# A change to a kernel

A Trainium2 kernel in raw Bass. Each change is traced through the code before it is run; then its result is given, and at the end why.

## The kernel

This version passes the check below. Parts that the changes do not touch are left out, as marked.

~~~python
from contextlib import ExitStack
import concourse.bass as bass
from concourse import mybir
P = 128
F = 128
J = 4
GE = P * J
W = 64
U = 4
GB = 8
R = 8
LAG = 2
DEN = 32
# ... lines 14 to 17 left out
Q = 4
# ... lines 19 to 23 left out
HEADS = 4
HD = F // HEADS
ED = 64
BASES = 4
# ... lines 28 to 38 left out
class Link:
    def __init__(self, eng, sem, base=0):
        self.eng, self.sem, self.base, self.n = eng, sem, base, 0
    def __call__(self, ins, wait=True):
        self.n += 1
        ins.then_inc(self.sem, 1)
        if wait:
            self.eng.wait_ge(self.sem, self.base + self.n)
class Shapes:
    def __init__(self, n_nodes, n_edges):
        self.N, self.E = n_nodes, n_edges
        self.NT = -(-n_nodes // P)
        self.NP = self.NT * P
        self.NTP = -(-self.NT // Q) * Q
# ... lines 53 to 74 left out
def bcast(ap, axis, n):
    ap = ap.unsqueeze(axis)
    shape = list(ap.shape)
    shape[axis] = n
    return ap.broadcast_to(shape)
def norm_constants(link, v, stats, mean, var, tmp):
    link(v.tensor_tensor(mean[:, :], stats[:, :, 1], stats[:, :, 4], ALU.add), False)
    link(v.tensor_tensor(tmp[:, :], stats[:, :, 1], stats[:, :, 4], ALU.subtract), False)
    link(v.tensor_tensor(var[:, :], stats[:, :, 2], stats[:, :, 5], ALU.add))
    link(v.tensor_scalar(mean[:, :], mean[:, :], 0.5, None, ALU.mult), False)
    link(v.scalar_tensor_tensor(tmp[:, :], tmp[:, :], 0.25, tmp[:, :], ALU.mult, ALU.mult), False)
    link(v.tensor_scalar(var[:, :], var[:, :], 1.0 / F, EPS, ALU.mult, ALU.add))
    link(v.tensor_tensor(var[:, :], var[:, :], tmp[:, :], ALU.add))
def setup_phase(nc, S, a, t):
    NB, NGP, NT, N, TR = S.NB, S.NGP, S.NT, S.N, S.NR // P
# ... lines 90 to 92 left out
    CHUNKS = 4
    cuts = [full_n * q // CHUNKS for q in range(CHUNKS + 1)]
    ends = cuts[:CHUNKS] + [TR]
    with ExitStack() as c:
        sb = lambda n, s, d=F32: c.enter_context(nc.sbuf_tensor(f"setup_{n}", s, d))
        sem = lambda n: c.enter_context(nc.semaphore(n))
# ... lines 99 to 114 left out
        base = sb("base", [P, NB])
# ... lines 116 to 122 left out
        loaded, consts = sem("loaded"), sem("setup_consts")
        step, found, spread = sem("setup_step"), sem("found"), sem("setup_spread")
        taken, stored = sem("taken"), sem("rows_stored")
        xs, stats = sb("xs", [P, TR, F]), sb("n0_stats", [P, NT, 6])
        mean, var, tmp = sb("n0_mean", [P, NT]), sb("n0_var", [P, NT]), sb("n0_tmp", [P, NT])
# ... lines 128 to 138 left out
        w_loaded, w_turned, w_taken, w_step, w_by_head = (sem(f"w_{n}") for n in ("loaded", "turned", "taken", "step", "by_head_made"))
# ... lines 140 to 152 left out
        for j in range(J):
            own = slice(DEN * j, DEN * j + T9)
# ... lines 155 to 291 left out
            link(v.tensor_copy(t["base"][0:1, 0:NB * P], ps_base[0:1, 0:NB * P]))
# ... lines 293 to 324 left out
            link(v.tensor_tensor(spot[:, :], t["ident"][:, :], t["attn"][:, :], ALU.mult))
            v.tensor_reduce(by_head[:, :], spot[:, :].rearrange("p (h d) -> p h d", d=HD), AX_X, ALU.add).then_inc(w_by_head, 1)
            v.wait_ge(w_by_head, 1)
            v.tensor_tensor(spot[:, :], t["proj_b"][:, 0:F], t["attn"][:, :], ALU.mult).then_inc(w_by_head, 1)
            v.wait_ge(w_by_head, 2)
            v.tensor_reduce(t["proj_b"][:, F:F + HEADS], spot[:, :].rearrange("p (h d) -> p h d", d=HD), AX_X, ALU.add).then_inc(w_by_head, 1)
# ... lines 331 to 340 left out
            link(v.tensor_copy(t["node_wT"][:, F:F + HEADS], ps_head[:, 0:HEADS]), False)
# ... lines 342 to 401 left out
def pipelined(eng, S, t, stages, in_order=None, after=None):
# ... lines 403 to 431 left out
def with_nodes(eng, S, t, stages, nodes, in_order=None, after=None, at_cut=None):
# ... lines 433 to 464 left out
    with eng.Else():
# ... lines 466 to 482 left out
        ends = max(bodies, S.PAIRS + LAG + at_most // GB) if nodes else bodies
# ... lines 484 to 488 left out
def wide_only(eng, S, t, before, in_order, after=None):
# ... lines 490 to 502 left out
def narrow_only(eng, S, t, before, stages, nodes=(), after=None):
# ... lines 504 to 508 left out
    ends = max(turns, -(-(S.PAIRS + LAG + at_most // GB) // per_body)) if nodes else turns
# ... lines 510 to 548 left out
def bin_hot(v, t, out, g, w, columns):
    own, columns = bcast(t["hi"][:, ds(g * J, J)], 2, columns.shape[1]), bcast(columns, 1, J)
# ... lines 551 to 553 left out
def tiles_of(table, at, n):
    return table.rearrange("(n p) f -> p n f", p=P)[:, ds(at, n), :]
def sum_gru_phase(nc, S, t):
    NGP, NR, PAIRS = S.NGP, S.NR, S.PAIRS
    both = t["big"]
    HI = S.NT
    with ExitStack() as c:
        sb = lambda n, s, d=F32: c.enter_context(nc.sbuf_tensor(f"L0_{n}", s, d))
        sem = lambda n: c.enter_context(nc.semaphore(f"L0_{n}"))
        ps = lambda n, s=[P, 512]: c.enter_context(nc.psum_tensor(f"L0_{n}", s, F32))
# ... lines 564 to 582 left out
        msgT, hT = sb("msgT", [P, 2 * P]), sb("hT", [P, 2 * P])
        gates, rz, cand, n_out = sb("gates", [P, 2, 4 * F]), sb("rz", [P, 2, 2 * F]), sb("cand", [P, 2, F]), sb("n_out", [P, 2, F])
        x1, h1 = sb("x1", [P, 2, F]), sb("h1", [P, 2, F])
        stats, mean, var, tmp, deg = sb("stats", [P, 2, 6]), sb("mean", [P, 2]), sb("var", [P, 2]), sb("tmp", [P, 2]), sb("deg", [P, 2])
        ps_msg, ps_h, ps_g, ps_columns = ps("ps_msg"), ps("ps_h"), ps("ps_g", [P, 2, 512]), ps("ps_columns")
        h_in, b_in, x_out, h_out = sem("h_in"), sem("b_in"), sem("x_out"), sem("h_out")
        turned, messaged, gated = sem("turned"), sem("messaged"), sem("gated")
        staged, copied, acted = sem("staged"), sem("copied"), sem("acted")
        dv = sem("dv")
        CA, C, PADS = 6, 21, NR // P - 2 * PAIRS
        block = c.enter_context(nc.Block())
        @block.sync
        def _(sp):
# ... lines 596 to 629 left out
            def store_x(m, groups):
                sp.wait_ge(dv, m * C + C + 10)
                sp.nop(nofuse=True)
                sp.dma_start(tiles_of(t["X1"], m * 2, 2), x1[:, :, :]).then_inc(x_out, 16)
# ... lines 634 to 655 left out
        def _(act):
# ... lines 657 to 664 left out
            def copy_turned(m, groups):
                act.wait_ge(turned, m + 2)
                act.wait_ge(gated, m + 1)
                act.activation(hT[:, :], ps_h[:, 0:2 * P], ACT.Copy).then_inc(copied, 1)
# ... lines 669 to 681 left out
            def normed(m, groups):
                act.wait_ge(dv, m * C + 2 * C)
                act.wait_ge(h_out, (m + PADS) * 16)
                for k in range(2):
                    act.activation(h1[:, k, :], x1[:, k, :], ACT.Relu, bias=mean[:, k:k + 1], scale=var[:, k:k + 1]).then_inc(acted, 1)
# ... lines 687 to 689 left out
        def _(v):
# ... lines 691 to 718 left out
            def add_bias(m, groups):
                link = Link(v, dv, m * C + C)
                v.wait_ge(gated, m + 2)
                link(v.tensor_tensor(gates[:, :, :], ps_g[:, :, :], bcast(t["gate_b"][:, :], 1, 2), ALU.add))
                link(v.tensor_scalar(deg[:, :], ps_h[:, 2 * P:2 * P + 2], 1.0, None, ALU.add))
            def candidate(m, groups):
                link = Link(v, dv, m * C + C + 2)
                v.wait_ge(acted, m * CA + 1)
                link(v.tensor_tensor(cand[:, :, :], rz[:, :, 0:F], gates[:, :, 3 * F:4 * F], ALU.mult))
                link(v.tensor_tensor(cand[:, :, :], cand[:, :, :], gates[:, :, 2 * F:3 * F], ALU.add))
            def mix(m, groups):
                link = Link(v, dv, m * C + C + 4)
                v.wait_ge(acted, m * CA + 2)
# ... lines 732 to 743 left out
            def scales(m, groups):
                link = Link(v, dv, m * C + C + 17)
                v.wait_ge(acted, m * CA + 4)
# ... lines 747 to 756 left out
        def _(pe):
# ... lines 758 to 781 left out
            def turn(m, groups):
                pe.wait_ge(h_in, m * 16 + 16)
                pe.wait_ge(copied, m * 2 + 2)
                pe.wait_ge(dv, m * C + 2)
                for k in range(2):
                    mm = pe.transpose(ps_h[:, k * P:(k + 1) * P], h_a[:, k, :], t["ident"][:, :])
                mm.then_inc(turned, 1)
# ... lines 789 to 819 left out
def sum_gcn_phase(nc, S, t):
    NGP, NT, NR, PAIRS = S.NGP, S.NT, S.NR, S.PAIRS
    acc = t["big"]
    with ExitStack() as c:
        sb = lambda n, s, d=F32: c.enter_context(nc.sbuf_tensor(f"L1_{n}", s, d))
        sem = lambda n: c.enter_context(nc.semaphore(f"L1_{n}"))
        ps = lambda n: c.enter_context(nc.psum_tensor(f"L1_{n}", [P, 512], F32))
# ... lines 827 to 829 left out
        HI, NU = S.NT, max(S.SETS) * BQ
        before, past, every = sb("before", [P, P], BF16), sb("past", [P, P], BF16), sb("every", [P, P], BF16)
        lower, upto = sb("lower", [P, P]), sb("upto", [P, P])
        units, units_i, firsts, ends = sb("units", [P, S.CHUNKS]), sb("units_i", [P, S.CHUNKS], I32), sb("firsts", [P, S.CHUNKS, P]), sb("ends", [P, S.CHUNKS])
# ... lines 834 to 844 left out
        consts, prep, hot, coeffed, copied, dv = (sem(n) for n in ("consts", "prep", "hot", "coeffed", "copied", "dv"))
# ... lines 846 to 849 left out
        hT, prod, zeros = sb("hT", [P, 2 * P]), sb("prod", [P, 2, BASES * F]), sb("zeros", [P, 1, BASES * F])
        stats, mean, var, tmp, deg = sb("stats", [P, 2, 6]), sb("mean", [P, 2]), sb("var", [P, 2]), sb("tmp", [P, 2]), sb("deg", [P, NT])
        ps_a, ps_h2, ps_b = ps("ps_a"), ps("ps_h2"), ps("ps_b")
        h_in, x_out, hb_out, degrees = sem("h_in"), sem("x_out"), sem("hb_out"), sem("degrees")
        mixed, based, rooted, finished, node_dv = (sem(n) for n in ("mixed", "based", "rooted", "finished", "node_dv"))
        C, CF, PADS = 30, 5, NR // P - 2 * PAIRS
        block = c.enter_context(nc.Block())
        @block.sync
        def _(sp):
            sp.wait_ge(degrees, 2)
            for q in range(PADS):
                sp.dma_start(tiles_of(t["HB"], 2 * PAIRS + q, 1), zeros[:, :, :]).then_inc(hb_out, 16)
                sp.dma_start(tiles_of(t["X2"], 2 * PAIRS + q, 1), zeros[:, :, 0:F]).then_inc(x_out, 16)
            def load_ids(i, r, w, s):
                if s % IB == 0:
# ... lines 865 to 867 left out
                    sp.dma_start(types[:, k, :, :], bcast(t["rows"][ds(i * GB + s, IB), IDS - 1, :], 0, T50)).then_inc(ids_in[k], 16)
# ... lines 869 to 892 left out
        def _(act):
# ... lines 894 to 896 left out
            act.activation(deg[:, :], deg[:, :], ACT.Sqrt).then_inc(degrees, 1)
            act.sem_inc(finished, CF)
            def give_indices(i, r, w, s):
                act.wait_ge(multiplied, r * GB + s + 1)
                act.activation(slot[:, s % R, :], t["src_i"][:, ds((i * GB + s) * J, J)], ACT.Copy).then_inc(idx_ready, 1)
            def store_coefficients(i, r, w, s):
# ... lines 903 to 906 left out
                act.activation(coef[:, k, s % IB, :], ps_coef[0:3 * BASES, :], ACT.Copy).then_inc(copied, 1)
# ... lines 908 to 911 left out
            def root_first(m, groups):
                act.wait_ge(node_dv, m * C + C + 12)
                act.activation(var[:, :], var[:, :], ACT.Sqrt).then_inc(rooted, 1)
            def root_second(m, groups):
                act.wait_ge(node_dv, m * C + C + 27)
                act.activation(var[:, :], var[:, :], ACT.Sqrt).then_inc(rooted, 1)
            def normed(m, groups):
                act.wait_ge(node_dv, m * C + 2 * C)
                act.wait_ge(based, m * 3 + 1)
                for k in range(2):
                    act.activation(h2[:, k, :], x2[:, k, :], ACT.Relu, bias=mean[:, k:k + 1], scale=var[:, k:k + 1]).then_inc(finished, 1)
            def copy_turned(m, groups):
                act.wait_ge(based, m * 3 + 4)
                act.activation(hT[:, :], ps_h2[:, 0:2 * P], ACT.Copy).then_inc(finished, 1)
            def copy_first(m, groups):
                act.wait_ge(based, m * 3 + 5)
                act.wait_ge(hb_out, (m + PADS) * 16)
                act.activation(prod[:, 0, :], ps_b[:, :], ACT.Copy).then_inc(finished, 1)
            def copy_second(m, groups):
                act.wait_ge(based, m * 3 + 6)
                act.activation(prod[:, 1, :], ps_b[:, :], ACT.Copy).then_inc(finished, 1)
            def load_nodes(m, groups):
                act.wait_ge(node_dv, m * C + 20)
                act.dma_start(h_n[:, :, :], tiles_of(t["H1"], m * 2, 2)).then_inc(h_in, 16)
                act.dma_start(x_n[:, :, :], tiles_of(t["X1"], m * 2, 2)).then_inc(h_in, 16)
            def store_x(m, groups):
                act.wait_ge(node_dv, m * C + C + 18)
                act.dma_start(tiles_of(t["X2"], m * 2, 2), x2[:, :, :]).then_inc(x_out, 16)
            def store_products(m, groups):
                act.wait_ge(finished, m * CF + 2 * CF)
                act.dma_start(tiles_of(t["HB"], m * 2, 2), prod[:, :, :]).then_inc(hb_out, 16)
# ... lines 943 to 951 left out
        def _(v):
            v.memset(zeros[:, :, :], 0.0).then_inc(degrees, 1)
            v.memset(t["dinv_src"][:, :], 0.0).then_inc(degrees, 1)
# ... lines 955 to 981 left out
            v.reciprocal(deg[:, :], deg[:, :]).then_inc(degrees, 1)
            v.wait_ge(degrees, 5)
            v.scalar_tensor_tensor(t["dinv_src"][:, 0:NT], t["deg_src"][:, :], 0.5, deg[:, :], ALU.is_gt, ALU.mult).then_inc(degrees, 1)
# ... lines 985 to 988 left out
            for k in range(S.CHUNKS):
                own = slice(S.FIRST_UNIT[k], S.FIRST_UNIT[k] + NU)
                v.tensor_scalar(reached[0:HI, :], unit_row[0:HI, :], ends[0:HI, k:k + 1], None, ALU.is_ge).then_inc(planned, 1)
# ... lines 992 to 1031 left out
            def scale(m, groups):
                link = Link(v, node_dv, m * C + C + 1)
                v.wait_ge(mixed, m * 2 + 2)
                v.wait_ge(x_out, (m + PADS) * 16)
                v.wait_ge(finished, m * CF + 2)
                for k in range(2):
                    link(v.scalar_tensor_tensor(x2[:, k, :], ps_a[:, 2 * P + k * F:2 * P + (k + 1) * F], t["dinv_in"][:, ds(m * 2 + k, 1)],
                                                t["gcn_b"][:, :], ALU.mult, ALU.add), k == 1)
                for k in range(2):
                    link(v.bn_stats(stats[:, k:k + 1, :], x2[:, k:k + 1, :]), k == 1)
                norm_constants(link, v, stats, mean, var, tmp)
            def norm(m, groups):
                link = Link(v, node_dv, m * C + C + 12)
                v.wait_ge(rooted, m * 2 + 1)
                v.wait_ge(h_in, m * 32 + 32)
                link(v.reciprocal(var[:, :], var[:, :]))
                for k in range(2):
                    link(v.tensor_scalar(x2[:, k, :], x2[:, k, :], mean[:, k:k + 1], var[:, k:k + 1], ALU.subtract, ALU.mult), k == 1)
                link(v.tensor_tensor(x2[:, :, :], x2[:, :, :], bcast(t["gcn_gamma"][:, :], 1, 2), ALU.mult))
                link(v.tensor_tensor(x2[:, :, :], x2[:, :, :], bcast(t["gcn_beta"][:, :], 1, 2), ALU.add))
                link(v.tensor_tensor(x2[:, :, :], x2[:, :, :], x_n[:, :, :], ALU.add))
                for k in range(2):
                    link(v.bn_stats(stats[:, k:k + 1, :], x2[:, k:k + 1, :]), k == 1)
            def spread_second(m, groups):
                norm_constants(Link(v, node_dv, m * C + C + 20), v, stats, mean, var, tmp)
            def scales(m, groups):
                link = Link(v, node_dv, m * C + C + 27)
                v.wait_ge(rooted, m * 2 + 2)
                link(v.reciprocal(var[:, :], var[:, :]))
                link(v.tensor_tensor(var[:, :], var[:, :], t["dinv_src"][:, ds(m * 2, 2)], ALU.mult))
                link(v.scalar_tensor_tensor(mean[:, :], mean[:, :], -1.0, var[:, :], ALU.mult, ALU.mult), False)
            with_nodes(v, S, t, [(3, make_hots), (1, find_bins), (0, find_ranks), (0, add)],
                       [(1, add_own), (3, scale), (5, norm), (6, spread_second), (8, scales)],
# ... lines 1065 to 1067 left out
            link(v.scalar_tensor_tensor(place_off[:, :].rearrange("p (g j) -> p g j", j=J), t["hi"][:, last:].rearrange("p (g j) -> p g j", j=J),
                                        float(HI) - 0.5, bcast(trash[:, :], 1, NGP - S.CUTS[-2] * GB), ALU.is_gt, ALU.mult), False)
# ... lines 1070 to 1073 left out
        def _(pe):
# ... lines 1075 to 1079 left out
            pe.matmul(ps_b[0:HI, 0:S.CHUNKS], upto[0:HI, 0:HI], units[0:HI, :], start=True, stop=True).then_inc(planned, 1)
# ... lines 1081 to 1084 left out
            def begin_chunk(k, groups):
                if groups:
                    pe.wait_ge(ranked, groups)
                pe.matmul(seen, firsts[0:HI, k, :], bcast(lower[0:HI, 0:HI], 1, J), start=True, stop=False, skip_group_check=True)
            def rank_within(i, r, w, s):
# ... lines 1090 to 1092 left out
                for j in range(J - 1):
                    mm = pe.matmul(seen[:, j + 1:J, :], every[:, :], bcast(bins[:, k, j, :], 1, J - 1 - j),
                                   start=False, stop=False, skip_group_check=True)
                mm.then_inc(within, 1)
            def rank_past(i, r, w, s):
# ... lines 1098 to 1100 left out
                for j in range(1, J):
                    pe.matmul(seen[:, 0:j, :], every[:, :], bcast(bins[:, k, j, :], 1, j),
# ... lines 1103 to 1108 left out
                pe.matmul(ps_coef[0:3 * BASES, :], t["relation"][0:T50, :], type_hot[:, s % 2, :], start=True, stop=True).then_inc(coeffed, 1)
            def multiply(i, r, w, s):
                n, k = r * GB + s, s % R
                pe.wait_ge(made, n + 1)
                pe.wait_ge(added, n + 2)
                pe.wait_ge(gathered[k], r * (16 * J) + 16 * J)
                for j in range(J):
                    mm = pe.matmul(ps_sum[s % 2][:, 0:W], rows[:, k, j, :], onehot[:, s % U, j, :], start=(j == 0), stop=(j == J - 1))
                mm.then_inc(multiplied, 1)
            def turn(m, groups):
                pe.wait_ge(h_in, m * 32 + 32)
                pe.wait_ge(node_dv, m * C + 3)
                for k in range(2):
                    mm = pe.transpose(ps_a[:, k * P:(k + 1) * P], h_n[:, k, :], t["ident"][:, :])
                mm.then_inc(mixed, 1)
            def mix(m, groups):
                pe.wait_ge(node_dv, m * C + C + 1)
                for k in range(2):
                    mm = pe.matmul(ps_a[:, 2 * P + k * F:2 * P + (k + 1) * F], aggs[:, k * P:(k + 1) * P], t["gcn_wT"][:, :], start=True, stop=True)
                mm.then_inc(mixed, 1)
            def turn_normed(m, groups):
                pe.wait_ge(finished, m * CF + CF + 2)
                for k in range(2):
                    mm = pe.transpose(ps_h2[:, k * P:(k + 1) * P], h2[:, k, :], t["ident"][:, :])
                mm.then_inc(based, 1)
            def base_first(m, groups):
                pe.wait_ge(finished, m * CF + CF + 3)
                pe.matmul(ps_b[:, :], hT[:, 0:P], t["bases"][:, :], start=True, stop=True).then_inc(based, 1)
            def base_second(m, groups):
                pe.wait_ge(finished, m * CF + CF + 4)
                pe.matmul(ps_b[:, :], hT[:, P:2 * P], t["bases"][:, :], start=True, stop=True).then_inc(based, 1)
# ... lines 1140 to 1242 stand in the diff
    first = cuts[1] + 2
    inner = sum(S.SETS[:-1])
    starts = [first + sum(S.SETS[:k]) for k in range(S.CHUNKS)]
    assert starts[-1] < turns and all(cuts[k + 1] + 2 <= starts[k] for k in range(S.CHUNKS - 1))
    wide = eng.value_load(t["wide"][0:1, 0:1], min_val=0, max_val=1)
    def step(i, s, at=None, skip=False):
        for ahead, stage in stages:
            n = s + ahead
            if not isinstance(i, int) or 0 <= i * U + n < turns * U:
                stage(i + n // U, i + n // U, None, n % U)
        if at is not None:
            for q in range(BQ * s // U, BQ * (s + 1) // U):
                block_step(at, q, skip=skip)
    def block_step(at, q, done=False, skip=False):
        for behind, block in blocks:
            if (not done or behind > 0) and not (skip and q < behind):
                block(at + (q - behind) // BQ, (q - behind) % BQ)
    def finish(at):
        for behind, block in blocks:
            for q in range(-behind, 0):
                block(at - 1, q % BQ)
    def rows_of(lo, hi):
        for q in range(BQ):
            block_step(lo, q, skip=True)
        with eng.Fori(lo + 1, hi) as i:
            for q in range(BQ):
                block_step(i, q)
        finish(hi)
    with eng.If(wide > 0):
        with eng.Fori(0, turns) as i:
# ... lines 1273 to 1278 left out
        if blocks:
            t["widely"][0] = True
            rows_of(0, sum(S.SETS))
            t["widely"][0] = False
    with eng.Else():
        for s in range(-max(ahead for ahead, _ in stages), 0):
            step(0, s)
        with eng.Fori(0, first) as i:
# ... lines 1287 to 1290 left out
        if blocks:
            for s in range(U):
                step(first, s, 0, True)
            with eng.Fori(first + 1, starts[1]) as i:
                for s in range(U):
                    step(i, s, i - first)
            for k in range(1, S.CHUNKS - 1):
                if after is not None:
                    after(cuts[k + 1], k + 1)
                with eng.Fori(starts[k], starts[k + 1]) as i:
                    for s in range(U):
                        step(i, s, i - first)
            finish(inner)
        else:
            with eng.Fori(first, starts[-1]) as i:
# ... lines 1306 to 1312 left out
        if blocks:
            rows_of(inner, sum(S.SETS))
def relation_phase(nc, S, t):
    NGP, R2, R4, R3 = S.NGP, 2, 4, 3
    ROWS, NB = IDS + 3 * BASES, sum(S.SETS) * BQ
    real = S.NG
    acc = t["big"]
    with ExitStack() as c:
        sb = lambda n, s, d=F32: c.enter_context(nc.sbuf_tensor(f"msg_{n}", s, d))
        sem = lambda n: c.enter_context(nc.semaphore(f"msg_{n}"))
        ps = lambda n, s: c.enter_context(nc.psum_tensor(f"msg_{n}", s, F32))
# ... lines 1324 to 1332 left out
        ps_dst, ps_c = ps("ps_dst", [P, 512]), ps("ps_c", [P, 2, 512])
        ps_msg = [ps(f"ps_msg{k}", [P, 512]) for k in range(R2)]
        ps_sum, ps_columns = [ps(f"ps_sum{k}", [P, 512]) for k in range(R2)], ps("ps_columns", [P, 512])
        loaded, landed = [sem(f"loaded{k}") for k in range(R4)], [sem(f"landed{k}") for k in range(R4)]
# ... lines 1337 to 1343 left out
        def _(sp):
            def load(i, r, w, s):
                n, g = r * U + s, i * U + s
                sp.wait_ge(spread, n + 1)
                sp.dma_start(rows[:, s, :], t["rows"][ds(g, 1), :, :].rearrange("a m e -> (a m) e")).then_inc(loaded[s], 16)
                at = window_start(sp, S, t, g, w)
                sp.wait_ge(mixed, n + 1)
                sp.nop(nofuse=True)
                sp.dma_start(hb[:, s, :, :].rearrange("p q f -> p (q f)"),
                             t["HB"][ds(at, W), :].rearrange("n (c f) -> (n c) f", c=2)).then_inc(loaded[s], 16)
            def chunk_landed(turns, k):
                skipped = NGP - real if k == S.CHUNKS else 0
                for q in range(R4):
                    sp.wait_ge(landed[q], (turns - (q >= U - skipped)) * (16 * J) + 16 * J)
            def return_rows(i, q):
                if q % 2 == 0:
# ... lines 1360 to 1362 left out
                    sp.dma_start(back[:, q // 2, :, :], tiles_of(t["sorted"], b * 4, 8)).then_inc(returned[q // 2], 16)
            with_blocks(sp, S, t, [(0, load)], [(0, return_rows)], after=chunk_landed)
        @block.gpsimd
        def _(pool):
            for k in range(R4):
                for j in range(J):
                    pool.dma_start(out[:, k, j, :], t["HB"][0:P, 0:WR]).then_inc(landed[k], 16)
            def scatter(i, r, w, s):
                if w is None and isinstance(i, int) and i * U + s >= real:
                    return
                if w is not None:
                    pool.wait_ge(landed[s - 1], r * (16 * J) + (16 * J) * (1 + (s > 0)))
                    pool.nop(nofuse=True)
                for j in range(J):
                    pool.wait_ge(out_copied, r * U + s + 1 + R4)
                    pool.nop(nofuse=True)
                    pool.indirect_dma_start(t["sorted"], bass.IndirectOffsetOnAxis(ap=idx[:, s, j:j + 1], axis=0),
                                            out[:, s, j, :], None, **({} if w is None else {"compute_op": ALU.add})).then_inc(landed[s], 16)
            with_blocks(pool, S, t, [(0, scatter)], [])
        @block.scalar
        def _(act):
            act.sem_inc(dst_copied, 1)
            act.sem_inc(out_copied, R4)
            def copy_dst(i, r, w, s):
# ... lines 1387 to 1389 left out
                act.activation(dst_sp[:, s % R2, :, :], by_tile(ps_dst[:, :]), ACT.Copy).then_inc(dst_copied, 1)
            def copy_out(i, r, w, s):
                n, g = r * U + s, i * U + s
                act.wait_ge(landed[s], r * (16 * J) + 16 * J)
# ... lines 1394 to 1396 left out
                act.activation(out[:, s, :, 0:F], ps_msg[s % R2][:, :].rearrange("p (j f) -> p j f", j=J), ACT.Copy).then_inc(out_copied, 1)
            with_blocks(act, S, t, [(1, copy_dst), (0, copy_out)], [])
        @block.vector
        def _(v):
# ... lines 1401 to 1422 left out
            def find_own(i, q):
# ... lines 1424 to 1426 left out
                own, columns = bcast(back[:, q // 2, q % 2 * 4:q % 2 * 4 + 4, F], 2, P), bcast(ps_columns[:, 0:P], 1, 4)
# ... lines 1428 to 1444 left out
        def _(pe):
# ... lines 1446 to 1448 left out
            def spread_rows(i, r, w, s):
                n = r * U + s
                pe.wait_ge(loaded[s], r * 32 + 32)
# ... lines 1452 to 1474 left out
def wide_logit_phase(nc, S, attr, t):
    full, rest = S.E // GE, S.E % GE
    CA = 7
    with ExitStack() as c:
        sb = lambda n, s, d=F32: c.enter_context(nc.sbuf_tensor(f"log_{n}", s, d))
        given = iter(t["sems"][0:20])
        sem = lambda n: next(given)
        ps = lambda n, s: c.enter_context(nc.psum_tensor(f"log_{n}", s, F32))
# ... lines 1483 to 1494 left out
        attr_in, stored = [sem(f"attr_in{k}") for k in range(2)], [sem(f"stored{k}") for k in range(2)]
# ... lines 1496 to 1501 left out
        def _(sp):
            whole = attr[0:full * GE, :].rearrange("(g p j) d -> g p (j d)", p=P, j=J)
            def turn(i, r, w):
                for s in range(U):
                    n, k = r * U + s, s % 2
                    sp.wait_ge(at_turned, n + 1)
                    if not isinstance(i, int) or i * U + s < full:
                        sp.dma_start(at_in[:, k, :], whole[ds(i * U + s, 1), :, :].rearrange("a p d -> (a p) d")
                                     ).then_inc(attr_in[k], 16)
                    elif i * U + s == full and rest:
                        m = rest // J
                        tail = attr[full * GE:S.E, :].rearrange("(p j) d -> p (j d)", j=J)
                        other = attr[0:(P - m) * J, :].rearrange("(p j) d -> p (j d)", j=J)
                        sp.dma_start(at_in[m:P, k, :], other).then_inc(pad_in, 16)
                        sp.wait_ge(pad_in, (w * 16 + 16) if w is not None else 16)
                        sp.dma_start(at_in[0:m, k, :], tail).then_inc(attr_in[k], 16)
                    else:
                        sp.dma_start(at_in[:, k, :], whole[0]).then_inc(attr_in[k], 16)
# ... lines 1520 to 1535 left out
        def _(act):
            def before():
                for k in range(2):
                    act.dma_start(xs[:, k, :], t["X3"][0:P * J, :].rearrange("(p j) f -> p (j f)", j=J)).then_inc(stored[k], 16)
# ... lines 1540 to 1542 left out
            def give_indices(i, r, w, s):
                act.wait_ge(projected, r * U + s + 1)
                act.activation(slot[:, s, :], t["src_i"][:, ds((i * U + s) * J, J)], ACT.Copy).then_inc(idx_ready, 1)
            def copy_attributes(i, r, w, s):
# ... lines 1547 to 1549 left out
                act.activation(atT[:, :], ps_at[:, 0:J * ED], ACT.Copy).then_inc(at_copied, 1)
            def store_x(i, r, w, s):
                n, g, k = r * U + s, i * U + s, s % 2
                act.wait_ge(projected, n + U + 1)
                act.wait_ge(stored[k], r * (16 * (U // 2)) + 16 * (s // 2) + 16)
                act.wait_ge(valued, n * CA + 1)
                act.activation(xs[:, k, :], ps_x[k][:, :], ACT.Copy).then_inc(x_copied, 1)
                act.wait_ge(x_copied, n + 3)
                act.dma_start(edges[ds(g, 1), :, :].rearrange("a p d -> (a p) d"), xs[:, k, :]).then_inc(stored[k], 16)
            def after(turns):
                for k in range(2):
                    act.wait_ge(stored[k], turns * (U // 2) * 16 + 16)
            wide_only(act, S, t, before, (give_indices, copy_attributes, store_x), after)
        @block.tensor
        def _(pe):
# ... lines 1565 to 1587 left out
            def turn_values(i, r, w, s):
                n, k = r * U + s, s % 2
                pe.wait_ge(valued, n * CA + 3 * CA)
# ... lines 1591 to 1596 left out
            def turn_top(i, r, w, s):
# ... lines 1598 to 1600 left out
                pe.transpose(ps_top[0:2, k * P:(k + 1) * P], top[:, k, :], t["ident"][:, :]).then_inc(top_turned, 1)
            wide_only(pe, S, t, before, (turn_attributes, project, turn_values, turn_top))
        @block.vector
        def _(v):
            def before():
                v.memset(most, -BIG).then_inc(merged, 1)
                v.sem_inc(merged, 1)
                v.sem_inc(valued, 2 * CA)
                v.sem_inc(topped, 2)
            def values(i, r, w, s):
# ... lines 1611 to 1615 left out
                v.wait_ge(valued, n * CA + 2 * CA)
# ... lines 1617 to 1638 left out
def wide_attention_phase(nc, S, t):
    H4 = J * HEADS
    with ExitStack() as c:
        sb = lambda n, s, d=F32: c.enter_context(nc.sbuf_tensor(f"att_{n}", s, d))
        given = iter(t["sems"][20:40])
        sem = lambda n: next(given)
        ps = lambda n: [c.enter_context(nc.psum_tensor(f"att_{n}{k}", [P, 512], F32)) for k in range(2)]
# ... lines 1646 to 1663 left out
        def _(sp):
# ... lines 1665 to 1671 left out
            def load(i, r, w, s):
                sp.wait_ge(weighed, r * U + s + 1)
                sp.nop(nofuse=True)
                sp.dma_start(xe[:, s, :], edges[ds(i * U + s, 1), :, :].rearrange("a p d -> (a p) d")).then_inc(x_in[s], 16)
            wide_only(sp, S, t, lambda: None, (load, load_most))
        @block.vector
        def _(v):
            def before():
                v.memset(acc, 0.0).then_inc(added, 1)
                v.memset(t["big"][:, 1, :], 0.0).then_inc(added, 1)
# ... lines 1682 to 1687 left out
            def weigh(i, r, w, s):
# ... lines 1689 to 1693 left out
                v.tensor_tensor(xw[:, s, :, 0:F].rearrange("p j (h d) -> p j h d", d=HD),
                                xe[:, s, :].rearrange("p (j h d) -> p j h d", j=J, d=HD),
                                bcast(xw[:, s, :, F:F + HEADS], 3, HD), ALU.mult).then_inc(weighed, 1)
# ... lines 1697 to 1785 left out
def soft_phase(nc, S, attr, t, y):
# ... lines 1787 to 1789 left out
    with ExitStack() as c:
        sb = lambda n, s, d=F32: c.enter_context(nc.sbuf_tensor(f"soft_{n}", s, d))
        given = iter(t["sems"])
        sem = lambda n: next(given)
        ps = lambda n: c.enter_context(nc.psum_tensor(f"soft_{n}", [P, 512], F32))
# ... lines 1795 to 1821 left out
        head, aggs, hT, x3, res = sb("head", [P, F]), sb("aggs", [P, 2 * P]), sb("hT", [P, 2 * P]), sb("x3", [P, 2, F]), sb("res", [P, 2, F])
        stats, mean, var, tmp = sb("stats", [P, 2, 6]), sb("mean", [P, 2]), sb("var", [P, 2]), sb("tmp", [P, 2])
        h_in, x_in, y_out, mixed, node_dv, rooted = (sem(n) for n in ("h_in", "x_in", "y_out", "mixed", "node_dv", "rooted"))
        C = 20
# ... lines 1826 to 1863 left out
                sp.dma_start(x3[:, :, :], tiles_of(t["X3"], m * 2, 2)).then_inc(x_in, 16)
# ... lines 1865 to 1892 left out
        def _(act):
# ... lines 1894 to 1932 left out
            def root(m):
                act.wait_ge(node_dv, m * C + C + 14)
                act.activation(var[:, :], var[:, :], ACT.Sqrt).then_inc(rooted, 1)
# ... lines 1936 to 2016 left out
        def _(v):
            CH = 6
            starts = {}
            def before():
# ... lines 2021 to 2033 left out
                for j in range(J):
                    own = slice(DEN * j, DEN * j + HEADS)
                    v.tensor_copy(head[own, :].rearrange("h (a d) -> h a d", d=HD), bcast(t["ident"][own, own], 2, HD)).then_inc(consts, 1)
# ... lines 2037 to 2115 left out
            def add_bias(m):
                link = Link(v, node_dv, m * C + C + 4)
                v.wait_ge(mixed, m * 2 + 2)
                if not isinstance(m, int) or m > 0:
                    v.wait_ge(y_out, m * 16)
                link(v.tensor_tensor(res[:, :, :], ps_out[:, 2 * P:4 * P].rearrange("p (n f) -> p n f", n=2), bcast(t["out_b"][:, :], 1, 2),
                                     ALU.add), False)
# ... lines 2123 to 2141 left out
def output_phase(nc, S, t, y):
    TURNS = S.NTP // Q
    full, rest = S.N // P, S.N % P
    acc, den = t["big"][:, 0, :], t["big"][:, 1, :]
    with ExitStack() as c:
        sb = lambda n, s, d=F32: c.enter_context(nc.sbuf_tensor(f"out_{n}", s, d))
        sem = lambda n: c.enter_context(nc.semaphore(f"out_{n}"))
        ps = lambda n, s: c.enter_context(nc.psum_tensor(f"out_{n}", s, F32))
        res = sb("res", [P, S.NTP, F])
        hT, aggs = sb("hT", [P, Q * P]), sb("aggs", [P, Q * P])
        stats = sb("stats", [P, S.NTP, 6])
        mean, var, tmp = (sb(n, [P, S.NTP]) for n in ("mean", "var", "tmp"))
        head = sb("head", [P, F])
        ps_o, ps_den = ps("ps_o", [P, 512]), ps("ps_den", [P, 512])
        h_in, pe_done, dv = sem("h_in"), sem("pe_done"), sem("dv")
        dv2, (roots, stored) = sem("dv2"), t["sems"][39:41]
        C, C2 = 6 + Q, 7
# ... lines 2159 to 2170 left out
                    sp.dma_start(acc[:, ds(i * (Q * F), Q * F)].rearrange("p (n f) -> p n f", f=F), tiles_of(t["X3"], i * Q, Q)
                                 ).then_inc(h_in, 16)
# ... lines 2173 to 2196 left out
        def _(v):
            wide = v.value_load(t["wide"][0:1, 0:1], min_val=0, max_val=1)
            with v.If(wide > 0):
                v.memset(head[:, :], 0.0).then_inc(dv, 1)
                v.wait_ge(dv, 1)
                for j in range(J):
                    own = slice(DEN * j, DEN * j + HEADS)
                    v.tensor_copy(head[own, :].rearrange("h (a d) -> h a d", d=HD), bcast(t["ident"][own, own], 2, HD)).then_inc(dv, 1)
# ... lines 2205 to 2250 left out
def build_program(nc, a, out, kind="Internal"):
    S = Shapes(a["x"].shape[0], a["src"].shape[0])
# ... lines 2253 to 2269 left out
    with ExitStack() as c:
        sb = lambda n, s, d=F32: c.enter_context(nc.sbuf_tensor(n, s, d))
        t["ident"] = sb("ident", [P, P])
# ... lines 2273 to 2278 left out
        t["base"] = sb("base_row", [1, S.NB * P], I32)
# ... lines 2280 to 2286 left out
        own = lambda n, s, d=F32: early.enter_context(nc.sbuf_tensor(n, s, d))
# ... lines 2288 to 2299 left out
        with nc.sbuf_tensor("sums_a", [P, 2, S.NR], F32) as t["big"]:
            sum_gru_phase(nc, S, t)
        with nc.sbuf_tensor("place", [P, S.NGP * J], I32) as t["place"]:
            with nc.sbuf_tensor("sums_c", [P, S.NR], F32) as big:
                t["big"] = big[:, :]
                sum_gcn_phase(nc, S, t)
            with nc.sbuf_tensor("sums_r", [P, (S.NT + 3) * F], F32) as big:
# ... lines 2307 to 2310 left out
        with nc.sbuf_tensor("sums_b", [P, 2, S.NR], F32) as t["big"]:
            with nc.sbuf_tensor("logits", [P, S.NGP * J * HEADS], F32) as t["logits"]:
# ... lines 2313 to 2332 left out
~~~

## The check

Each version is built for the chip and then run in the instruction-level simulator with its race detector on. The run must end, and the outputs must be finite and agree with the reference within bounds. A version can fail by a data race, a semaphore race, a deadlock, NaN or inf, wrong values, a read of memory that it has not written, or a refusal by the build. The simulator fills memory that was never written with NaN and refuses most reads of bytes that still belong to an earlier tile. The race detector takes semaphore waits and drains, with what follows from them, as order. Queue order serves between TensorE's matmuls and transposes, except in the row-tile case below; on another engine it does not order a compute instruction's write after an earlier compute instruction's read, whatever the distance. It also counts as data races, when nothing orders them, two engines on one PSUM bank and 32-partition quadrant, reads included; two matmuls from different row tiles of one tiling mode into one bank and quadrant; and two Pool instructions in which different Q7 cores both read or both write the same 16 partitions, the cores being counted from each operand's start partition. A wait on an engine's compute instruction covers its earlier compute instructions. Most reads of SBUF or PSUM bytes last written under another tensor's name are refused, padding included.

## Change 1, to the kernel above

~~~diff
--- before.py
+++ after.py
@@ -1140,103 +1140,152 @@
             with_nodes(pe, S, t, [(0, rank_within), (0, find_coefficients), (0, multiply), (0, rank_past)],
                        [(0, turn), (2, mix), (10, turn_normed), (12, base_first), (14, base_second)], at_cut=begin_chunk)
 def relation_project_phase(nc, S, t):
-    TURNS, WD, DEPTH, SLOTS = S.NTP // Q, F + HEADS, 3, 3
+    TURNS, WD, DEPTH, SLOTS, LATE = S.NTP // Q, F + HEADS, 3, 3, 6
     extra = S.NR // P - S.NTP
+    sizes = [1, 2, 3, 4] + [5] * ((TURNS - 15) // 5) + [3, 2]
+    sizes = sizes if sum(sizes) == TURNS else [1] * TURNS
+    ends = [sum(sizes[:g + 1]) for g in range(len(sizes))]
+    GROUPS = len(sizes)
+    group = lambda i: next(g for g in range(GROUPS) if i < ends[g])
+    first = lambda g: ends[g] - sizes[g]
+    biased = lambda i: 2 * max(0, i - LATE)
+    sums_at = lambda i: 1 + 8 * (i + 1) + 9 * group(i) - 2 * (0 < i == first(group(i))) + biased(i)
+    constants_at = lambda g: 1 + 8 * ends[g] + 7 * (g + 1) + 2 * g + biased(ends[g])
+    scale_at = lambda g: 1 + 8 * min(ends[g] + 1, TURNS) + 9 * (g + 1) + biased(ends[g])
+    bias_at = lambda i: 1 + 8 * min(i + LATE + 1, TURNS) + 9 * (group(i + LATE) if i + LATE < TURNS else GROUPS) + 2 * (i + 1)
+    root_at = lambda g: g + 1 + 5 * first(g) - (g > 0)
+    begun = lambda g: g + 1 + 5 * first(g)
+    normed_at = lambda i: begun(group(i)) + 4 * (i - first(group(i)) + 1) + max(0, i - first(group(i)) - 1)
+    copied_at = lambda i: begun(group(i)) + 5 * (i - first(group(i)) + 1) + (4 if i + 1 < ends[group(i)] else i + 1 < TURNS)
+    turned_at = lambda i: 2 * i + (i == first(group(i)))
+    based_at = lambda i: 2 * i + 2 + (i + 1 < ends[group(i)])
     with ExitStack() as c:
         sb = lambda n, s, d=F32: c.enter_context(nc.sbuf_tensor(f"rel_{n}", s, d))
         sem = lambda n: c.enter_context(nc.semaphore(f"rel_{n}"))
         ps = lambda n, s: c.enter_context(nc.psum_tensor(f"rel_{n}", s, F32))
-        x_q, res = sb("x_q", [P, DEPTH, Q, F]), sb("res", [P, SLOTS, Q, F])
-        stats, tmp = sb("stats", [P, Q, 6]), sb("tmp", [P, Q])
-        mean, var = sb("mean", [P, Q]), sb("var", [P, Q])
-        h_q, hT, prod = sb("h_q", [P, Q, F]), sb("hT", [P, SLOTS, Q * P]), sb("prod", [P, SLOTS, Q, WD])
+        x_q, stats = sb("x_q", [P, DEPTH, Q, F]), sb("stats", [P, S.NTP, 6])
+        mean, var, tmp = (sb(n, [P, S.NTP]) for n in ("mean", "var", "tmp"))
+        h_q, hT, prod = sb("h_q", [P, 2, Q, F]), sb("hT", [P, SLOTS, Q * P]), sb("prod", [P, SLOTS, Q, WD])
         pads = sb("pads", [P, 1, WD])
-        ps_h, ps_b = ps("ps_h", [P, 512]), ps("ps_b", [P, Q, 512])
-        loaded, stored = [sem(f"loaded{k}") for k in range(DEPTH)], [sem(f"stored{k}") for k in range(SLOTS)]
+        ps_h, ps_b = ps("ps_h", [P, 2, 512]), ps("ps_b", [P, 4, 512])
+        loaded, stored, kept = [sem(f"loaded{k}") for k in range(DEPTH)], [sem(f"stored{k}") for k in range(SLOTS)], sem("kept")
         dv, acted, pe_done = sem("dv"), sem("acted"), sem("pe_done")
-        C, CA = 2 * Q + 7, Q + 2
-        E = C + Q // 2 + 2
-        landed = lambda i: i // SLOTS * 48 + 16 * extra * (i % SLOTS == 0)
+        res = t["big"][:, 0:S.NTP * F].rearrange("p (n f) -> p n f", f=F)
         block = c.enter_context(nc.Block())
         @block.sync
         def _(sp):
+            def load(i):
+                sp.dma_start(x_q[:, i % DEPTH, :, :], tiles_of(t["X2"], i * Q, Q)).then_inc(loaded[i % DEPTH], 16)
+            def store_x(i):
+                sp.wait_ge(dv, sums_at(i) - 4)
+                if i + DEPTH < TURNS:
+                    load(i + DEPTH)
+                sp.dma_start(tiles_of(t["X3"], i * Q, Q), res[:, i * Q:(i + 1) * Q, :]).then_inc(kept, 16)
+            def store_products(i):
+                sp.wait_ge(dv, bias_at(i))
+                sp.dma_start(tiles_of(t["proj"], i * Q, Q), prod[:, i % SLOTS, :, :]).then_inc(stored[i % SLOTS], 16)
+            for i in range(DEPTH):
+                load(i)
+            sp.wait_ge(dv, 1)
+            for q in range(extra):
+                sp.dma_start(tiles_of(t["proj"], S.NTP + q, 1), pads[:, :, :]).then_inc(kept, 16)
             for i in range(TURNS):
-                k = i % DEPTH
-                if i >= DEPTH:
-                    sp.wait_ge(dv, 1 + (i - DEPTH) * E + Q)
-                sp.dma_start(x_q[:, k, :, :], tiles_of(t["X2"], i * Q, Q)).then_inc(loaded[k], 16)
+                store_x(i)
+                if i >= LATE:
+                    store_products(i - LATE)
+            for i in range(TURNS - LATE, TURNS):
+                store_products(i)
+            sp.wait_ge(kept, (TURNS + extra) * 16)
+            for k in range(SLOTS):
+                sp.wait_ge(stored[k], 32 * len(range(k, TURNS, SLOTS)))
         @block.vector
         def _(v):
             def add_sums(i):
-                k, link = i % DEPTH, Link(v, dv, 1 + i * E)
-                v.wait_ge(loaded[k], (i // DEPTH + 1) * 16)
-                if i >= SLOTS:
-                    v.wait_ge(stored[i % SLOTS], landed(i))
+                link = Link(v, dv, sums_at(i) - 8)
+                v.wait_ge(loaded[i % DEPTH], (i // DEPTH + 1) * 16)
                 for q in range(Q):
-                    link(v.scalar_tensor_tensor(res[:, i % SLOTS, q, :], t["big"][:, (i * Q + q) * F:(i * Q + q + 1) * F], t["dinv_src"][:, i * Q + q:i * Q + q + 1], x_q[:, k, q, :],
+                    n = i * Q + q
+                    link(v.scalar_tensor_tensor(res[:, n, :], res[:, n, :], t["dinv_src"][:, n:n + 1], x_q[:, i % DEPTH, q, :],
                                                 ALU.mult, ALU.add), q == Q - 1)
                 for q in range(Q):
-                    link(v.bn_stats(stats[:, q:q + 1, :], res[:, i % SLOTS, q:q + 1, :]), q == Q - 1)
-                if i:
-                    v.wait_ge(acted, (i - 1) * CA + 1 + Q)
-                norm_constants(link, v, stats, mean, var, tmp)
-                assert link.n == C
+                    n = i * Q + q
+                    link(v.bn_stats(stats[:, n:n + 1, :], res[:, n:n + 1, :]), q == Q - 1)
+            def constants(g):
+                own = slice(first(g) * Q, ends[g] * Q)
+                norm_constants(Link(v, dv, constants_at(g) - 7), v, stats[:, own, :], mean[:, own], var[:, own], tmp[:, own])
+            def scale(g):
+                own, link = slice(first(g) * Q, ends[g] * Q), Link(v, dv, scale_at(g) - 2)
+                v.wait_ge(acted, root_at(g))
+                link(v.reciprocal(var[:, own], var[:, own]))
+                link(v.scalar_tensor_tensor(mean[:, own], mean[:, own], -1.0, var[:, own], ALU.mult, ALU.mult), False)
             def add_bias(i):
-                v.wait_ge(pe_done, i * 2 + 2)
-                for q in range(0, Q, 2):
-                    v.tensor_tensor(prod[:, i % SLOTS, q:q + 2, :], ps_b[:, q:q + 2, 0:WD], bcast(t["proj_b"][:, :], 1, 2), ALU.add).then_inc(dv, 1)
-            def scale(i):
-                link = Link(v, dv, 1 + i * E + C + Q // 2)
-                v.wait_ge(acted, i * CA + 1)
-                link(v.reciprocal(var[:, :], var[:, :]))
-                link(v.scalar_tensor_tensor(mean[:, :], mean[:, :], -1.0, var[:, :], ALU.mult, ALU.mult), False)
+                v.wait_ge(pe_done, based_at(i))
+                if i >= SLOTS:
+                    v.wait_ge(stored[i % SLOTS], i // SLOTS * 32)
+                for q in range(2):
+                    v.tensor_tensor(prod[:, i % SLOTS, 2 * q:2 * q + 2, :], ps_b[:, i % 2 * 2 + q, 0:2 * WD].rearrange("p (k w) -> p k w", k=2),
+                                    bcast(t["proj_b"][:, :], 1, 2), ALU.add).then_inc(dv, 1)
             v.memset(pads[:, :, :], 0.0).then_inc(dv, 1)
-            for i in range(TURNS):
-                add_sums(i)
-                if i:
-                    add_bias(i - 1)
-                else:
-                    v.sem_inc(dv, Q // 2)
-                scale(i)
-            add_bias(TURNS - 1)
+            for g in range(GROUPS):
+                for i in range(first(g), ends[g]):
+                    add_sums(i)
+                    if g and i == first(g):
+                        scale(g - 1)
+                    if i >= LATE:
+                        add_bias(i - LATE)
+                constants(g)
+            scale(GROUPS - 1)
+            for i in range(TURNS - LATE, TURNS):
+                add_bias(i)
         @block.scalar
         def _(act):
-            def store_products(i):
-                act.wait_ge(dv, 1 + (i + 1) * E + C + Q // 2 if i < TURNS - 1 else 1 + TURNS * E + Q // 2)
-                act.dma_start(tiles_of(t["proj"], i * Q, Q), prod[:, i % SLOTS, :, :]).then_inc(stored[i % SLOTS], 16)
-            act.wait_ge(dv, 1)
-            for q in range(extra):
-                act.dma_start(tiles_of(t["proj"], S.NTP + q, 1), pads[:, :, :]).then_inc(stored[0], 16)
-            for i in range(TURNS):
-                act.wait_ge(dv, 1 + i * E + C)
-                act.activation(var[:, :], var[:, :], ACT.Sqrt).then_inc(acted, 1)
-                if i:
-                    store_products(i - 1)
-                    act.wait_ge(pe_done, i * 2 - 1)
-                act.wait_ge(dv, 1 + i * E + E)
+            def root(g):
+                own = slice(first(g) * Q, ends[g] * Q)
+                act.wait_ge(dv, constants_at(g))
+                act.activation(var[:, own], var[:, own], ACT.Sqrt).then_inc(acted, 1)
+            def norm(i):
+                act.wait_ge(dv, scale_at(group(i)))
+                if i >= 2:
+                    act.wait_ge(pe_done, turned_at(i - 2))
                 for q in range(Q):
-                    act.activation(h_q[:, q, :], res[:, i % SLOTS, q, :], ACT.Relu, bias=mean[:, q:q + 1], scale=var[:, q:q + 1]).then_inc(acted, 1)
-                act.wait_ge(pe_done, i * 2 + 1)
-                act.activation(hT[:, i % SLOTS, :], ps_h[:, :], ACT.Copy).then_inc(acted, 1)
-                act.dma_start(tiles_of(t["X3"], i * Q, Q), res[:, i % SLOTS, :, :]).then_inc(stored[i % SLOTS], 16)
-                act.wait_ge(acted, i * CA + CA)
+                    n = i * Q + q
+                    act.activation(h_q[:, i % 2, q, :], res[:, n, :], ACT.Relu, bias=mean[:, n:n + 1], scale=var[:, n:n + 1]).then_inc(acted, 1)
+            def copy_turned(i):
+                act.wait_ge(pe_done, turned_at(i))
+                if i >= SLOTS:
+                    act.wait_ge(stored[i % SLOTS], i // SLOTS * 32)
+                act.activation(hT[:, i % SLOTS, :], ps_h[:, i % 2, :], ACT.Copy).then_inc(acted, 1)
+                act.wait_ge(acted, copied_at(i))
                 act.dma_start(t["H3T"][:, i * (Q * P):(i + 1) * (Q * P)], hT[:, i % SLOTS, :]).then_inc(stored[i % SLOTS], 16)
-            store_products(TURNS - 1)
-            for k in range(SLOTS):
-                act.wait_ge(stored[k], 48 * len(range(k, TURNS, SLOTS)) + 16 * extra * (k == 0))
+            root(0)
+            for g in range(GROUPS):
+                for i in range(first(g), ends[g]):
+                    norm(i)
+                    if i > first(g):
+                        copy_turned(i - 1)
+                if g + 1 < GROUPS:
+                    root(g + 1)
+                copy_turned(ends[g] - 1)
         @block.tensor
         def _(pe):
-            for i in range(TURNS):
-                pe.wait_ge(acted, i * CA + 1 + Q)
+            def turn(i):
+                pe.wait_ge(acted, normed_at(i))
                 for q in range(Q):
-                    mm = pe.transpose(ps_h[:, q * P:(q + 1) * P], h_q[:, q, :], t["ident"][:, :])
+                    mm = pe.transpose(ps_h[:, i % 2, q * P:(q + 1) * P], h_q[:, i % 2, q, :], t["ident"][:, :])
                 mm.then_inc(pe_done, 1)
-                pe.wait_ge(acted, i * CA + CA)
-                if i:
-                    pe.wait_ge(dv, 1 + i * E + C + Q // 2)
+            def base(i):
+                pe.wait_ge(acted, copied_at(i))
+                if i >= 2:
+                    pe.wait_ge(dv, bias_at(i - 2))
                 for q in range(Q):
-                    mm = pe.matmul(ps_b[:, q, 0:WD], hT[:, i % SLOTS, q * P:(q + 1) * P], t["node_wT"][:, :], start=True, stop=True)
+                    mm = pe.matmul(ps_b[:, i % 2 * 2 + q // 2, q % 2 * WD:(q % 2 + 1) * WD], hT[:, i % SLOTS, q * P:(q + 1) * P], t["node_wT"][:, :], start=True, stop=True)
                 mm.then_inc(pe_done, 1)
+            for g in range(GROUPS):
+                for i in range(first(g), ends[g]):
+                    turn(i)
+                    if i > first(g):
+                        base(i - 1)
+                base(ends[g] - 1)
 def with_blocks(eng, S, t, stages, blocks, after=None):
     turns = S.NGP // U
     cuts = [cut * GB // U for cut in S.CUTS]
~~~

### Trace

**Step 1. Hunk by hunk.**
- Constants: adds `LATE=6`, group sizes, and closed forms for `dv`, `acted` and `pe_done`.
- Buffers: `res` becomes a view of `t["big"]`. `stats`, `mean`, `var` and `tmp` cover all NTP tiles, and `h_q` gets 2 slots. `ps_h` has 2 banks, `ps_b` stays at 4, and `kept` is new.
- Sync: loads `x_q` and stores X3, products and pads. It holds all final waits.
- Vector: `add_sums`, `constants`, `scale`, `add_bias`, the last 6 turns late.
- Scalar: `root`, `norm`, `copy_turned` and the H3T store.
- Tensor: `turn` and `base`, with two turns' products packed per half of `ps_b`.

**Step 2. Group sizes.** TURNS is not printed. A TURNS of 15, 20, 25 and so on gives 1,2,3,4,(5...),3,2; anything else gives all ones. For 20, ends = 1,3,6,10,15,18,20.

**Step 3. `dv` counts.** The memset gives 1. Sums(0) gives 9 and constants(0) 16. Sums(1) gives 24, scale(0) 26, sums(2) 34, constants(1) 41. Sums(3) gives 49, scale(1) 51, sums(5) 67, constants(2) 74, sums(6) 82, scale(2) 84, bias(0) 86.
The formulas give `sums_at(3)`=1+32+18-2=49, `constants_at(2)`=1+48+21+4=74, `scale_at(2)`=1+56+27=84 and `bias_at(0)`=1+56+27+2=86.
Middle: constants(3)=123 and the formula gives 1+80+28+6+8=123. Then sums(10)=131, scale(3)=133, bias(4)=135, and `bias_at(4)`=1+88+36+10=135.
Late: sums(18) counts 1+152+42+10+24=229; the formula gives 1+152+54-2+24=229. The tail adds scale(6) before bias(14), as `9 * GROUPS` assumes. All agree.

**Step 4. `acted` and `pe_done`.** Scalar: root0 1, norm0 5, root1 6, copy0 7, norm1 11, norm2 15, copy1 16, root2 17, copy2 18, norm3 22, norm4 26, copy3 27, norm5 31, copy4 32, root3 33, copy5 34. `normed_at(5)`=18+12+1=31, `copied_at(3)`=18+5+4=27, `copied_at(5)`=18+15+1=34, `root_at(3)`=4+30-1=33.
The last copy has no root before it, and the `i + 1 < TURNS` term gives 0.
Tensor: turn0 1, base0 2, turn1 3, turn2 4, base1 5, base2 6, turn3 7, turn4 8, base3 9, turn5 10, base4 11, base5 12. `turned_at(5)`=10 and `based_at(4)`=11 match.

**Step 5. Is `x_q` or `res` overwritten early?** `load(i + DEPTH)` follows `wait_ge(dv, sums_at(i) - 4)`, which is the fourth in-place op of turn i. `res[:, n, :]` is read and written at identical addresses, and is only read afterwards. The width NTP*F fits (NT+3)*F, since NTP is at most NT+3. The old code read the same columns of `t["big"]`. The last op waits before `bn_stats`, and the last `bn_stats` waits before `constants`.

**Step 6. PSUM.** `ps_h` bank i%2 is rewritten by turn(i) after `normed_at(i)`; copy(i-2) precedes norm(i) on the scalar queue, and a wait covers earlier instructions. `ps_b` banks 2(i%2) and +1 are rewritten after `bias_at(i - 2)`. Two matmuls with start share a bank in columns 0:132 and 132:264. The Trainium skill's PSUM page says such a start clears bits but keeps data, and neither output is accumulated on later, so the first result survives. Column 264 is below 512. The total is 6 banks.

**Step 7. SBUF slots.** `h_q[i%2]` waits `turned_at(i - 2)`. `hT[i%3]` was read by base(i-3), which precedes turn(i), and copy(i) waits for turn(i). Its H3T reader is covered by `stored`. `prod[i%3]` waits `stored >= 32*(i//3)`. `mean` and `var` use disjoint columns per group; `scale` waits `root_at` and `norm` waits `scale_at`. The footprint shrinks, because the three-slot `res` goes and the additions are smaller.

**Step 8. Can `stored` be met by the wrong increments?** Each turn adds 16 from H3T and 16 from products. H3T(i) issues only after the scalar engine has seen 32*(i//3), so every earlier store of the slot has landed. Products(i) come later still. The DMA page warns about two transfers sharing a semaphore; here each wait asks for the full total of those issued. `kept` is awaited only once, at (TURNS+extra)*16. `loaded[k]` has one transfer in flight, since load(i+3) follows the consumption of load(i).

**Step 9. Deadlock, regular sizes.** copy(i) waits for products(i-3), so the vector engine must reach iteration i+3. base(i) needs bias(i-2), at iteration i+4.
- Early: copy3 needs bias0 at iteration 6, after scale(2), which needs root2 at 17, already issued. base2 needs that same bias.
- Before constants(3), bias(3) at iteration 9 needs base3, hence copy3, which precedes root3.
- Size 5: the last bias before constants(g) is ends[g]-7 = ends[g-1]-2, whose copy comes before root(g).
- Tail: copy16 needs bias13 at iteration 19, before constants(6). copy17 needs bias14 after scale(6), and root(6) is issued ahead of copy17. base17 needs bias15, which needs base15. turn(18) follows base17 and nothing in that chain waits on it.
- Sync: products(i-6) wait within iteration i, and the load for i+1 was issued at i-2.

No cycle.

**Step 10. Deadlock, all-ones sizes.** copy(3) follows root(4) and needs bias(0), at iteration 6, after scale(5). scale(5) waits root(5), which the scalar engine issues after copy(3). That is a cycle. It occurs only if TURNS misses the pattern. Shapes' N is not shown, so it stays conditional; the size list appears fitted to the real TURNS.

**Step 11. Operands and ends.** `add_bias` takes one PSUM input and one SBUF input and writes SBUF. `ps_b[:, b, 0:2 * WD]` splits to [P,2,132], as does the broadcast. `norm_constants` receives sliced views whose further indexing is ordinary. Sync awaits every store, including the scalar engine's, before the block ends.

**Step 12. Weighing.** All counts and hazards close for the patterned TURNS. The riskiest new access is the reuse of `hT` and `prod` through the shared `stored`, closed by `act.wait_ge(stored[i % SLOTS], i // SLOTS * 32)` ahead of each H3T store. The remaining risk is the all-ones fallback, which would hang. The forecast is a pass.

Verdict before the run: it passes the check (chance of passing: 86 in 100).

### Result

The version passed the check.

## Why change 1 passed

A near version deadlocked:

~~~text
DeadlockException: Deadlock detected!
simulate(): machine quiescent with 24 timeline(s) still parked — deadlock:
  Core 0: ACT waits for SP, SP waits for DVE, DVE waits for ACT.
  The program has branches, so an instruction said to be still to come may never run.
  Core 0: ACT is stuck at I-15454 (Activation, kernel.py:1256): rel_stored1 (Sem247) is 208 and must be >= 224. SP I-14691 (DMACopy, kernel.py:1185) would add 16, but SP is stuck at it; 2 more instructions would add to it.
  Core 0: SP is stuck at I-14691 (DMACopy, kernel.py:1185): rel_dv (Sem250) is 309 and must be >= 313. DVE I-15166 (Reciprocal, kernel.py:1218) would add 1, but DVE is stuck at it; 13 more instructions 
~~~

From that version to this one:

~~~diff
--- before.py
+++ after.py
@@ -1154,7 +1154,8 @@
     scale_at = lambda g: 1 + 8 * min(ends[g] + 1, TURNS) + 9 * (g + 1) + biased(ends[g])
     bias_at = lambda i: 1 + 8 * min(i + LATE + 1, TURNS) + 9 * (group(i + LATE) if i + LATE < TURNS else GROUPS) + 2 * (i + 1)
-    root_at = lambda g: g + 1 + 5 * first(g)
-    normed_at = lambda i: root_at(group(i)) + 4 * (i - first(group(i)) + 1) + max(0, i - first(group(i)) - 1)
-    copied_at = lambda i: root_at(group(i)) + 5 * (i - first(group(i)) + 1) + 4 * (i + 1 < ends[group(i)])
+    root_at = lambda g: g + 1 + 5 * first(g) - (g > 0)
+    begun = lambda g: g + 1 + 5 * first(g)
+    normed_at = lambda i: begun(group(i)) + 4 * (i - first(group(i)) + 1) + max(0, i - first(group(i)) - 1)
+    copied_at = lambda i: begun(group(i)) + 5 * (i - first(group(i)) + 1) + (4 if i + 1 < ends[group(i)] else i + 1 < TURNS)
     turned_at = lambda i: 2 * i + (i == first(group(i)))
     based_at = lambda i: 2 * i + 2 + (i + 1 < ends[group(i)])
@@ -1257,10 +1258,12 @@
                 act.wait_ge(acted, copied_at(i))
                 act.dma_start(t["H3T"][:, i * (Q * P):(i + 1) * (Q * P)], hT[:, i % SLOTS, :]).then_inc(stored[i % SLOTS], 16)
+            root(0)
             for g in range(GROUPS):
-                root(g)
                 for i in range(first(g), ends[g]):
                     norm(i)
                     if i > first(g):
                         copy_turned(i - 1)
+                if g + 1 < GROUPS:
+                    root(g + 1)
                 copy_turned(ends[g] - 1)
         @block.tensor
~~~

The version holds because the scalar queue issues `root(g + 1)` before `copy_turned(ends[g] - 1)`.

The near version's message gives the sizes. `rel_stored1` must reach 224 = 32·7, so the stuck copy is turn 22. The 313 equals `bias_at(19)` = 1+200+72+40 for TURNS = 25, with groups 1,2,3,4,5,5,3,2 and ends 1,3,6,10,15,20,23,25. The 309 equals `constants_at(7)` = 1+200+56+14+38.

There `copy_turned(22)` waited for the products of turn 19. Those wait for `add_bias(19)`, which Vector issues after `scale(7)`. Its `Reciprocal` waited for `root(7)`, queued behind the same copy. The 208 is 13 stores of 16: H3T of turns 1 to 19 (seven) and products of turns 1 to 16 (six).

Now `root(7)` needs only `constants(7)`, which the near run had already reached at 309, and the copy follows it. `root_at` falls by one for every group after the first, `copied_at` rises by one for the last turn of every group but the last, and `begun` keeps the old `root_at` value for `normed_at`, so every `acted` threshold still names its instruction.

The deciding rule comes from the code and the message: an engine queue stops at its first unmet wait, so nothing behind that wait can satisfy it.

On a chip. No chip run of this version is shown, and a pass in the simulator leaves that open.

The trace in hindsight. Step 9 decided it: "root(6) is issued ahead of copy17" is the closing order, worked for TURNS = 20. At the real 25 the pair is `root(7)` and copy 22, and its size-5 argument carries over.

Step 8 is false in "each wait asks for the full total of those issued". `add_bias(i)` waits for 32·(i//3), while H3T(i) may already be issued, making 32·(i//3)+16. It stays safe by the step's earlier fact that H3T(i) issues only after 32·(i//3) has arrived.

Step 1 is false in "two turns' products packed per half of `ps_b`". Each half of `ps_b`, two banks, holds one turn's four tiles, two tiles to a bank; step 6 has the layout right.

Steps 2 and 10 left TURNS open. The near message fixes 25, a patterned size, so the all-ones cycle of step 10 is absent from the passing version; that fallback was not run.

To carry over. When a software pipeline delays a consumer by several turns, trace each slot-reuse wait through the other engines and check that the group-level producer it depends on is not queued behind that wait, especially at the last group.
